# Pool-engine half-height output sums: ordering waits around them, and their place in the GpSimd stream

A Trainium2 kernel in raw Bass, reviewed for correctness before it was run.

## The reference

~~~python
import numpy as np
import jax
import jax.numpy as jnp
def _softmax(x, axis=-1):
    return jax.nn.softmax(x, axis=axis)
def _gelu(x):
    return jax.nn.gelu(x, approximate=True)
def _silu(x):
    return jax.nn.silu(x)
def _sigmoid(x):
    return jax.nn.sigmoid(x)
def _layernorm(x, axis=-1, eps=1e-5):
    m = jnp.mean(x, axis=axis, keepdims=True)
    v = jnp.var(x, axis=axis, keepdims=True)
    return (x - m) / jnp.sqrt(v + eps)
def _scatter_add(tgt, idx, src, axis=0):
    return tgt.at[idx].add(src)
def _segment_sum(src, seg, n):
    return jax.ops.segment_sum(src, seg, n)
kernel_name = 'mk_adj_preln_d1_adj_512_c73bf2'
def setup_inputs(seed: int = 0):
    np.random.seed(seed)
    _w = jnp.asarray
    def _rec_inputs():
        import jax
        import jax.numpy as jnp
        _gk = jax.random.key(seed)
        x = -0.0002928 + 1 * jax.random.normal(jax.random.fold_in(_gk, 1), (16, 1024, 512), jnp.float32)
        _w = (1.0 + jnp.arange(1024, dtype=jnp.float32)) ** -0.5
        _w = _w / _w.mean()
        _pij = jnp.clip(0.0078125 * _w[:, None] * _w[None, :], 0.0, 1.0)
        _a = jax.random.uniform(jax.random.fold_in(_gk, 2), (1024, 1024)) < _pij
        _a = jnp.logical_or(_a, jnp.eye(1024, dtype=bool))
        _af = _a.astype(jnp.float32)
        adj = _af
        return x, adj
    x, adj = _rec_inputs()
    def _L0_gnn_setup():
        import jax, jax.numpy as jnp
        import numpy as np
        B, N, D = (4, 2048, 512)
        H, HD = (8, 64)
        key = jax.random.key(seed)
        ks = jax.random.split(key, 6)
        x = jax.random.normal(ks[0], (B, N, D), dtype=jnp.float32)
        adj = (jax.random.uniform(ks[1], (N, N)) < 0.1).astype(jnp.float32)
        adj = jnp.maximum(adj, jnp.eye(N, dtype=jnp.float32))
        s = 0.02
        Wq = jax.random.normal(ks[2], (D, H * HD), dtype=jnp.float32) * s
        Wk = jax.random.normal(ks[3], (D, H * HD), dtype=jnp.float32) * s
        Wv = jax.random.normal(ks[4], (D, H * HD), dtype=jnp.float32) * s
        bq = jnp.zeros((H * HD,), dtype=jnp.float32)
        bk = jnp.zeros((H * HD,), dtype=jnp.float32)
        bv = jnp.zeros((H * HD,), dtype=jnp.float32)
        return {'x': x, 'adj': adj, 'Wq': Wq, 'bq': bq, 'Wk': Wk, 'bk': bk, 'Wv': Wv, 'bv': bv}
    _L0_gnn_all = _L0_gnn_setup()
    _L0_gnn_in = {k: v for k, v in _L0_gnn_all.items() if k in ('Wq', 'bq', 'Wk', 'bk', 'Wv', 'bv', )}
    del _L0_gnn_all
    return {
        "x": x,
        "adj": adj,
        "L0_gnn_Wq": _L0_gnn_in["Wq"],
        "L0_gnn_bq": _L0_gnn_in["bq"],
        "L0_gnn_Wk": _L0_gnn_in["Wk"],
        "L0_gnn_bk": _L0_gnn_in["bk"],
        "L0_gnn_Wv": _L0_gnn_in["Wv"],
        "L0_gnn_bv": _L0_gnn_in["bv"],
    }
def reference(x, adj, L0_gnn_Wq, L0_gnn_bq, L0_gnn_Wk, L0_gnn_bk, L0_gnn_Wv, L0_gnn_bv):
    import jax
    import jax.numpy as jnp
    def _L0_gnn_ref(x, adj, Wq, bq, Wk, bk, Wv, bv):
        import jax, jax.numpy as jnp
        import numpy as np
        B, N, D = (4, 2048, 512)
        H, HD = (8, 64)
        b, n, _ = x.shape
        q = (x @ Wq + bq).reshape(b, n, H, HD)
        k = (x @ Wk + bk).reshape(b, n, H, HD)
        v = (x @ Wv + bv).reshape(b, n, H, HD)
        scores = jnp.einsum('bihd,bjhd->bhij', q, k) / jnp.sqrt(jnp.float32(HD))
        mask = jnp.where(adj == 0, jnp.float32(-1000000000.0), jnp.float32(0.0))
        scores = scores + mask[None, None, :, :]
        weights = jax.nn.softmax(scores, axis=-1)
        out = jnp.einsum('bhij,bjhd->bihd', weights, v)
        return out.reshape(b, n, H * HD)
    h = jnp.maximum(_layernorm(x, axis=-1), 0.0)
    x = x + _L0_gnn_ref(h, adj, L0_gnn_Wq, L0_gnn_bq, L0_gnn_Wk, L0_gnn_bk, L0_gnn_Wv, L0_gnn_bv)
    return x
_drawn_inputs = setup_inputs
def setup_inputs(seed=0):
    import zlib
    import numpy as np
    out = dict(_drawn_inputs(seed))
    spreads = {'L0_gnn_bq': (0.0, 0.8), 'L0_gnn_bk': (0.0, 0.8), 'L0_gnn_bv': (0.0, 0.1)}
    factors = {'L0_gnn_Wq': 7.476, 'L0_gnn_Wk': 6.99}
    for name, (base, spread) in spreads.items():
        noise = np.random.default_rng([zlib.crc32(name.encode()), seed]).standard_normal(out[name].shape)
        drawn = base * np.exp(spread * noise) if base else spread * noise
        out[name] = jnp.asarray(drawn.astype(out[name].dtype))
    for name, factor in factors.items():
        out[name] = (out[name] * factor).astype(out[name].dtype)
    return out
~~~

## The kernel before

This version failed with a data race:

~~~text
RaceCondition: Serialization hazard (Pool instruction with Q7 core 4 reading SBUF partitions 64-79 then Pool instruction with Q7 core 0 reading SBUF partitions 64-79): the earlier instruction is Pool instruction #70 and engine Pool is only synchronized with Pool instructions through #69 when the current instruction issues; two Q7 cores both reading, or both writing, the same 16 SBUF partitions at the same time can corrupt data and hang the Pool engine (seen on trn2 hardware). Make the Pool engine wait for the earlier instruction's completion before it issues the current one.
Earlier instruction:
I-1245 :  PL TensorTensor wait:S[ln_part]>=38 out=[dt.float32@rstd_set+4:[[8, 128], [1, 1]]] in=[dt.float32@rstd_set+4:[[8, 128], [1, 1]], dt.float32@minus_half_set:[[1, 128], [1, 1]]] op=AluOpType.pow  update:S[ln_part]++1
Current instruction:
I-1247 :  PL TensorTensor wait:S[o_moved]>=64 out=[dt.float32@outs_set+132608:[[2048, 64], [1, 512]]] in=[dt.float32@outs_set+132608:[[2048, 64], [1, 512]], dt.float32@oT_set+32768:[[512, 64], [1, 512]]] op=AluOpType.add  update:S[o_summed]++1
~~~

~~~python
from contextlib import ExitStack
import numpy as np
import concourse.bass as bass
from concourse import mybir
F32 = mybir.dt.float32
F32R = mybir.dt.float32r
BF16 = mybir.dt.bfloat16
ALU = mybir.AluOpType
ACT = mybir.ActivationFunctionType
AX = mybir.AxisListType
P = 128
B, N, D, H = 16, 1024, 512, 8
HD = D // H
C = D // P
NB = N // P
PAIRS = H // 2
GROUPS = 2 * H
GB = NB // 2
UNITS = GROUPS * NB
SBLOCKS = H * NB
SCALE = float(HD) ** -0.5
EPS = 1e-5
MASKED = 1.0e9
HALF = N // 2
RING = 8
LEAD = 5
LAG = 2
PT = 3
CHUNKS = ((1, 0), (0, 0), (0, 1), (1, 1))
Q_CHUNKS = [k for k, (w, _) in enumerate(CHUNKS) if w == 0]
K_CHUNKS = [k for k, (w, _) in enumerate(CHUNKS) if w == 1]
QK_SLOTS = ((3, 4), (5, 6), (8, 9), (11, 12))
QK_START = {32 * p + s: (p, k) for p in range(PAIRS) for k, (s, _) in enumerate(QK_SLOTS)}
QK_AT = {32 * p + s: (p, k) for p in range(PAIRS) for k, (_, s) in enumerate(QK_SLOTS)}
HIGH_AFTER = (1, 2)
LOW_AFTER = (1, 3)
HT_SLOTS = (71, 77, 80, 83, 87, 91, 94, 97)
HT_AT = {s: t for t, s in enumerate(HT_SLOTS)}
NORM_AT = {s - 2: t for t, s in enumerate(HT_SLOTS)}
STATS_SLOTS = (5, 7, 11, 13, 37, 39, 43, 45)
STATS_AT = {s: t for t, s in enumerate(STATS_SLOTS)}
STORE_AT, COPY_K_AT, WQK_AT = 12, (8, 15), 16
OUT_AT = (2, 10)
PER = UNITS // PAIRS
V_SLOTS = (121, 123, 124, 125, 126, 127)
V_FROM = V_SLOTS[0]
V_EARLY = len(V_SLOTS)
V_AT = {s: (1, j) for j, s in enumerate(V_SLOTS)} | {j: (0, V_EARLY + j) for j in range(NB - V_EARLY)}
V_SPLIT_AT = {s + 1: v for s, v in V_AT.items() if s + 1 < UNITS} | {0: (0, V_EARLY - 1)}
XLN = 2
XLN_USES = [len(range(r, NB, XLN)) for r in range(XLN)]
def some(n):
    return not (isinstance(n, int) and n <= 0)
def adj_preln_kernel(nc, x, adj, Wq, bq, Wk, bk, Wv, bv, out):
    with ExitStack() as ctx:
        def sb(name, shape, dt=F32):
            return ctx.enter_context(nc.sbuf_tensor(name, shape, dt))
        def sem(name):
            return ctx.enter_context(nc.semaphore(name))
        wqk_dram = nc.dram_tensor("wqk_split", [PAIRS, P, 2 * C * 2 * P], F32, kind="Internal").ap()
        probs = sb("probs", [P, RING, N])
        mask = sb("mask", [P, NB, N], BF16)
        hT = sb("hT", [P, 2, C, N], F32R)
        vs = sb("vs", [P, NB, H, 2 * HD], F32R)
        qA = sb("qA", [P, N], F32R)
        kA = sb("kA", [P, 2, N], F32R)
        qB = sb("qB", [P, 2, N], F32R)
        kB = sb("kB", [P, 2, 2, N], F32R)
        wv = sb("wv", [P, 2, C, D], F32R)
        wqk = sb("wqk", [P, 2, C, 2, P], F32R)
        pT = sb("pT", [P, PT, 2, GB * P], F32R)
        oT = sb("oT", [P, GB * P])
        outs = sb("outs", [P, 2, N])
        xres = outs[:, 0, :].rearrange("p (i c) -> p i c", c=P)
        oP = outs[:, 1, :].rearrange("p (f n) -> p f n", f=2)
        xln = sb("xln", [P, XLN, D])
        proj = sb("proj", [P, 2, HALF])
        bv_all = sb("bv_all", [P, D])
        bqk = sb("bqk", [P, 2, PAIRS])
        ident = sb("ident", [P, P])
        y = sb("y", [P, GB, 2, HD])
        negmax = sb("negmax", [P, RING])
        rowsum = sb("rowsum", [P, 2 * RING])
        rinv = sb("rinv", [P, 2, GB, 2])
        bn = sb("bn", [P, XLN, nc.vector.BN_STATS_DIM])
        mv = sb("mv", [P, NB, 2])
        rstd = sb("rstd", [P, NB])
        negmean = sb("negmean", [P, NB])
        minus_half = sb("minus_half", [P, 1])
        stage = probs[:, 0:6, :].rearrange("p a n -> p (a n)").rearrange(
            "p (w c n) -> p w c n", w=3, c=C)
        wqk_stage = vs[:, 2:8, :, :].rearrange("p a h d -> p (a h d)").rearrange(
            "p (r w c l n) -> p r w c l n", r=PAIRS - 1, w=2, c=C, l=2)
        x0 = [probs[:, 6:8, :].rearrange("p a (t n) -> p (a t) n", n=D),
              outs[:, :, :].rearrange("p a (t n) -> p (a t) n", n=D)]
        S = ctx.enter_context(nc.psum_tensor("S", [P, 2, N], F32))
        T = ctx.enter_context(nc.psum_tensor("T", [P, 2, GB * P], F32))
        O = ctx.enter_context(nc.psum_tensor("O", [P, GB * P], F32))
        misc = ctx.enter_context(nc.psum_tensor("misc", [P, D], F32))
        h_banks = [S[:, i, half * HALF:(half + 1) * HALF] for i in range(2) for half in range(2)]
        mm_banks = [T[:, 0, :], T[:, 1, :], O[:], misc[:]]
        w_in, adj_in = [sem(f"w_in{w}") for w in range(3)], [sem(f"adj_in{i}") for i in range(4)]
        x0_in, b_in = [sem(f"x0_in{i}") for i in range(4)], sem("b_in")
        wv_split, wqk_split = sem("wv_split"), sem("wqk_split")
        wqk_stored = [sem(f"wqk_stored{r}") for r in range(PAIRS)]
        w0_split = sem("w0_split")
        w_hi, wv_hi = sem("w_hi"), sem("wv_hi")
        mask_made, consts, ident_zero = sem("mask_made"), sem("consts"), sem("ident_zero")
        bias_made = sem("bias_made")
        wqk_in = sem("wqk_in")
        xln_in = [sem(f"xln_in{r}") for r in range(XLN)]
        xres_in, stored = sem("xres_in"), sem("stored")
        bn_done, mv_done, ln_part, ln_done = sem("bn_done"), sem("mv_done"), sem("ln_part"), sem("ln_done")
        h_turned, h_hi, h_lo = sem("h_turned"), sem("h_hi"), sem("h_lo")
        qk_mm, qk_evac, qk_high = sem("qk_mm"), sem("qk_evac"), sem("qk_high")
        q_low, k_low, k_copied = sem("q_low"), sem("k_low"), sem("k_copied")
        v_mm, v_biased, v_hi, v_ready = sem("v_mm"), sem("v_biased"), sem("v_hi"), sem("v_ready")
        scored, shifted, exped = sem("scored"), sem("shifted"), sem("exped")
        turned, p_hi, p_lo, contracted = sem("turned"), sem("p_hi"), sem("p_lo"), sem("contracted")
        inverted, y_copied = sem("inverted"), sem("y_copied")
        o_copied, o_moved, o_summed = sem("o_copied"), sem("o_moved"), sem("o_summed")
        o_turned, y_scaled, y_added = sem("o_turned"), sem("y_scaled"), sem("y_added")
        dve_passed, gp_passed, sp_passed = sem("dve_passed"), sem("gp_passed"), sem("sp_passed")
        block = ctx.enter_context(nc.Block())
        def qk_buffers(pair, second):
            if not second:
                return qA[:, :], kA[:, :, :]
            return qB[:, pair % 2, :], kB[:, pair % 2, :, :]
        def x_tile(b, t):
            return xln[:, t % XLN, :] if some(b) else x0[t // GB][:, t % GB, :]
        def before(b, slot, is_y, last):
            uses = []
            for s in range(slot + 1):
                if s in V_AT and not (last and s >= V_FROM):
                    nxt, j = V_AT[s]
                    uses.append((s, False, v_biased, NB * (b + nxt) + j + 1))
                if s in QK_START and not (last and QK_START[s][0] == PAIRS - 1):
                    p, k = QK_START[s]
                    uses.append((s, False, qk_evac, 4 * (PAIRS * b + p + 1) + k + 1))
                if s in HT_AT and not last:
                    uses.append((s, False, h_lo, NB * (b + 1) + HT_AT[s] + 1))
                if s % PER in OUT_AT and some(PAIRS * b + s // PER):
                    uses.append((s, True, y_copied, 2 * (PAIRS * b + s // PER) - 1 + OUT_AT.index(s % PER)))
            at = [n for n, use in enumerate(uses) if use[:2] == (slot, is_y)][0]
            if at == 0:
                return v_biased, NB * b + V_EARLY
            return uses[at - 1][2:]
        @block.sync
        def _(sp):
            def load_xln(b, t):
                sp.sem_inc(sp_passed)
                sp.dma_start(xln[:, t % XLN, :], x[b, t * P:(t + 1) * P, :]).then_inc(xln_in[t % XLN], 16)
            def load_xres(b, p):
                sp.sem_inc(sp_passed)
                src = x[b].rearrange("(i t) c -> t i c", t=P)[:, :, p * P:(p + 1) * P]
                sp.dma_start(xres[:], src).then_inc(xres_in, 16)
            def load_wqk(p):
                sp.dma_start(wqk[:].rearrange("p w c l n -> p (w c l n)").bitcast(F32),
                             wqk_dram[p]).then_inc(wqk_in, 16)
            def copy_k(b, p, half):
                cols = slice(half * HALF, (half + 1) * HALF)
                sp.wait_ge(k_low, 4 * (PAIRS * b + p) + 2 * (half + 1))
                for second in range(2):
                    _, k = qk_buffers(p, second)
                    own, other = (slice(0, HD), slice(HD, P))[::-1 if second else 1]
                    sp.dma_start(k[other, :, cols].bitcast(F32), k[own, :, cols].bitcast(F32)
                                 ).then_inc(k_copied, 16)
            def store(b, p):
                sp.sem_inc(sp_passed)
                dst = out[b].rearrange("(i t) c -> t i c", t=P)[:, :, p * P:(p + 1) * P]
                sp.dma_start(dst, xres[:]).then_inc(stored, 16)
            def move_o(b, g):
                n, half, second = GROUPS * b + g, g % 2, (g // 2) % 2
                sp.wait_ge(o_copied, n + 1)
                sp.sem_inc(sp_passed)
                used = 2 * (PAIRS * b + g // 4) + half - 1
                if some(used):
                    sp.wait_ge(o_turned, used)
                    sp.sem_inc(sp_passed)
                own, other = (slice(0, HD), slice(HD, P))[::-1 if second else 1]
                sp.dma_start(oP[own, half, :], oT[other, :]).then_inc(o_moved, 16)
            for w, src in enumerate((bq, bk)):
                sp.dma_start(bqk[:, w, :], src.rearrange("(r p) -> p r", p=P),
                             allow_slow_non_contiguous=True).then_inc(b_in, 16)
            sp.dma_start(bv_all[:], bv.partition_broadcast(P)).then_inc(b_in, 16)
            for i in range(4):
                src = x[0, 2 * i * P:(2 * i + 2) * P].rearrange("(t p) n -> p t n", p=P)
                sp.dma_start(x0[i // 2][:, 2 * (i % 2):2 * (i % 2) + 2], src).then_inc(x0_in[i], 16)
            for w, src in ((1, Wk), (0, Wq), (2, Wv)):
                sp.dma_start(stage[:, w], src.rearrange("(c p) n -> p c n", p=P)).then_inc(w_in[w], 16)
            adj_blocks = adj.rearrange("(i p) n -> p i n", p=P)
            def load_adj(i):
                sp.dma_start(probs[:, 2 * i:2 * i + 2, :], adj_blocks[:, 2 * i:2 * i + 2]).then_inc(adj_in[i], 16)
            sp.wait_ge(h_turned, GB)
            load_adj(3)
            for w in (1, 0):
                sp.wait_ge(w0_split, 2 - w)
                sp.wait_ge(wqk_split, (PAIRS - 1) * (2 - w))
                load_adj(w)
            sp.wait_ge(wv_split, 1)
            load_adj(2)
            def store_wqk(r):
                src = (wqk[:] if r == 0 else wqk_stage[:, r - 1]).rearrange("p w c l n -> p (w c l n)")
                sp.dma_start(wqk_dram[r], src.bitcast(F32)).then_inc(wqk_stored[r], 16)
            store_wqk(1)
            store_wqk(2)
            for half in range(2):
                copy_k(0, 0, half)
            store_wqk(3)
            store_wqk(0)
            sp.wait_ge(h_turned, NB)
            for t in range(XLN):
                load_xln(1, t)
            load_xres(0, 0)
            sp.wait_ge(qk_mm, 4)
            for r in range(PAIRS):
                sp.wait_ge(wqk_stored[r], 16)
            load_wqk(1)
            def body(b, first=False, last=False):
                for u in range(UNITS):
                    p, v = u // 32, u % 32
                    if u == 0 and not first and not last:
                        sp.wait_ge(h_turned, NB * (b + 1))
                        for t in range(XLN):
                            load_xln(b + 1, t)
                    if u % NB == LAG and not (first and u == LAG):
                        if u == LAG:
                            move_o(b - 1, GROUPS - 1)
                        else:
                            move_o(b, u // NB - 1)
                    if v == STORE_AT and not (first and p == 0):
                        sp.wait_ge(y_added, 2 * (PAIRS * b + p))
                        if p == 0:
                            store(b - 1, PAIRS - 1)
                        else:
                            store(b, p - 1)
                        sp.wait_ge(stored, 16 * (PAIRS * b + p))
                        load_xres(b, p)
                    if u in STATS_AT and not last:
                        t = STATS_AT[u]
                        sp.wait_ge(bn_done, NB * (b + 1) + t + 1)
                        load_xln(b + 1, (t + XLN) % NB)
                    for half in range(2):
                        if v == COPY_K_AT[half] and not (last and p == PAIRS - 1):
                            copy_k(b, p + 1, half)
                    if u in HT_AT and HT_AT[u] + XLN < NB and not last:
                        t = HT_AT[u]
                        sp.wait_ge(h_turned, NB * (b + 1) + t + 1)
                        load_xln(b + 1, t + XLN)
                    if v == WQK_AT and not (last and p >= PAIRS - 2):
                        sp.wait_ge(qk_mm, 4 * (PAIRS * b + p + 1) + 4)
                        load_wqk((p + 2) % PAIRS)
            body(0, first=True)
            with sp.Fori(0, B // 2 - 1) as two:
                body(2 * two + 1)
                body(2 * two + 2)
            body(B - 1, last=True)
            move_o(B - 1, GROUPS - 1)
            sp.wait_ge(y_added, 2 * PAIRS * B)
            store(B - 1, PAIRS - 1)
            sp.wait_ge(stored, 16 * B * PAIRS)
        @block.gpsimd
        def _(gp):
            gp.memset(ident[:], 0.0).then_inc(ident_zero, 1)
            gp.memset(minus_half[:], -0.5).then_inc(ident_zero, 1)
            gp.wait_ge(ident_zero, 2)
            gp.affine_select(out=ident[:], in_=ident[:], compare_op=ALU.not_equal, fill=1.0, base=0,
                             pattern=[[-1, P]], channel_multiplier=1).then_inc(consts, 1)
            def spread(b, t, tiles=1):
                n, ts = NB * b + t, slice(t, t + tiles)
                gp.wait_ge(mv_done, n + tiles)
                gp.sem_inc(gp_passed)
                gp.tensor_scalar(rstd[:, ts], mv[:, ts, 1], EPS, None, ALU.add).then_inc(ln_part, tiles)
                gp.tensor_scalar(negmean[:, ts], mv[:, ts, 0], -1.0, None, ALU.mult).then_inc(ln_part, tiles)
                gp.wait_ge(ln_part, 3 * n + 2 * tiles)
                gp.tensor_tensor(rstd[:, ts], rstd[:, ts], minus_half[:].to_broadcast([P, tiles]),
                                 ALU.pow).then_inc(ln_part, tiles)
            def normalise(b, t):
                r = t % XLN
                if some(b):
                    gp.wait_ge(xln_in[r], 16 * (XLN_USES[r] * (2 * b - 1) + t // XLN + 1))
                gp.wait_ge(ln_part, 3 * (NB * b + (t + 1 if some(b) else t // 2 * 2 + 2)))
                gp.sem_inc(gp_passed)
                tile = x_tile(b, t)
                gp.tensor_scalar(tile, tile, negmean[:, t:t + 1], rstd[:, t:t + 1],
                                 ALU.add, ALU.mult).then_inc(ln_done, 1)
            def split_v(b, j):
                gp.wait_ge(v_hi, NB * b + j + 1)
                v3 = vs[:, j, :, :].bitcast(F32)
                gp.tensor_tensor(vs[:, j, :, HD:], proj[:, j % 2, :].rearrange("p (h d) -> p h d", h=H),
                                 v3[:, :, :HD], ALU.subtract).then_inc(v_ready, 1)
            def low_k(b, p, k):
                n, half = 2 * (PAIRS * b + p) + K_CHUNKS.index(k), CHUNKS[k][1]
                cols = slice(half * HALF, (half + 1) * HALF)
                gp.wait_ge(qk_high, 4 * (PAIRS * b + p) * 2 + 2 * k + 2)
                for second in range(2):
                    _, hi_lo = qk_buffers(p, second)
                    rows = slice(HD * second, HD * second + HD)
                    gp.tensor_tensor(hi_lo[rows, 1, cols], proj[rows, k % 2, :],
                                     hi_lo[rows, 0, cols].bitcast(F32), ALU.subtract).then_inc(k_low, 1)
                    gp.wait_ge(k_low, 2 * n + 1 + second)
                gp.sem_inc(gp_passed)
            def sum_o(b, g):
                n, half, second = GROUPS * b + g, g % 2, (g // 2) % 2
                rows = slice(HD * second, HD * second + HD)
                gp.wait_ge(o_moved, 16 * (n + 1))
                gp.tensor_tensor(oP[rows, half, :], oP[rows, half, :], oT[rows, :], ALU.add).then_inc(o_summed, 1)
            def finish(b, p, half):
                n = 2 * (PAIRS * b + p) + half
                gp.wait_ge(y_copied, n + 1)
                gp.wait_ge(inverted, GROUPS * b + 4 * p + 2 + half + 1)
                gp.tensor_tensor(y[:], y[:], rinv[:, half].unsqueeze(3).to_broadcast([P, GB, 2, HD]),
                                 ALU.mult).then_inc(y_scaled, 1)
                gp.wait_ge(y_scaled, n + 1)
                if half == 0:
                    gp.wait_ge(xres_in, 16 * (PAIRS * b + p + 1))
                dst = xres[:, GB * half:GB * half + GB, :]
                gp.tensor_tensor(dst, dst, y[:].rearrange("p i l d -> p i (l d)"), ALU.add).then_inc(y_added, 1)
            for t in range(0, NB, 2):
                spread(0, t, 2)
                normalise(0, t)
                normalise(0, t + 1)
            for n in range(2 * (PAIRS - 1)):
                w, r = 1 - n // (PAIRS - 1), n % (PAIRS - 1)
                gp.wait_ge(w_hi, 2 + n + 1)
                parts = wqk_stage[:, r, w]
                gp.tensor_tensor(parts[:, :, 1, :], stage[:, w, :, (r + 1) * P:(r + 2) * P],
                                 parts[:, :, 0, :].bitcast(F32), ALU.subtract).then_inc(wqk_split, 1)
            for k in K_CHUNKS:
                low_k(0, 0, k)
            for j in range(V_EARLY - 1):
                split_v(0, j)
            def body(b, first=False, last=False):
                for u in range(UNITS):
                    if u in STATS_AT and not last:
                        spread(b + 1, STATS_AT[u])
                    if u in NORM_AT and not last:
                        normalise(b + 1, NORM_AT[u])
                    if u in V_SPLIT_AT and not (last and u > V_FROM):
                        nxt, j = V_SPLIT_AT[u]
                        split_v(b + nxt, j)
                    v = u - HIGH_AFTER[1]
                    if v in QK_AT and QK_AT[v][1] in K_CHUNKS and not (last and QK_AT[v][0] == PAIRS - 1):
                        low_k(b, QK_AT[v][0] + 1, QK_AT[v][1])
                    if u % NB == LAG + 3 and not (first and u == LAG + 3):
                        if u == LAG + 3:
                            sum_o(b - 1, GROUPS - 1)
                        else:
                            sum_o(b, u // NB - 1)
                    if u % PER - 1 in OUT_AT and not (first and u < PER):
                        if u < PER:
                            finish(b - 1, PAIRS - 1, OUT_AT.index(u % PER - 1))
                        else:
                            finish(b, u // PER - 1, OUT_AT.index(u % PER - 1))
            body(0, first=True)
            with gp.Fori(0, B // 2 - 1) as two:
                body(2 * two + 1)
                body(2 * two + 2)
            body(B - 1, last=True)
            sum_o(B - 1, GROUPS - 1)
            for half in range(2):
                finish(B - 1, PAIRS - 1, half)
        @block.tensor
        def _(pe):
            def turn_h(b, t, free=None, bank=misc):
                pe.wait_ge(ln_done, NB * b + t + 1)
                if free:
                    pe.wait_ge(*free)
                for c in range(C):
                    mm = pe.transpose(bank[:, c * P:(c + 1) * P], x_tile(b, t)[:, c * P:(c + 1) * P], ident[:])
                mm.then_inc(h_turned, 1)
            def project_qk(b, p, k, part, free=None, bank=misc[:]):
                w, half = CHUNKS[k]
                pair = PAIRS * b + p
                cols = slice(half * HALF, (half + 1) * HALF)
                if part == 0:
                    pe.wait_ge(h_lo, NB * (b + p // PAIRS) + GB * (half + 1))
                    if some(pair):
                        pe.wait_ge(wqk_in, 16 * pair)
                    else:
                        pe.wait_ge(w0_split, 2 if k else 1)
                    if free:
                        pe.wait_ge(*free)
                parts = [(c, wl, hl) for c in range(C) for wl, hl in ((0, 0), (0, 1), (1, 0))]
                count = len(parts) // 2
                for n in range(part * count, (part + 1) * count):
                    c, wl, hl = parts[n]
                    mm = pe.matmul(bank, wqk[:, w, c, wl, :], hT[:, hl, c, cols],
                                   start=n == 0, stop=n == len(parts) - 1)
                if part == 1:
                    mm.then_inc(qk_mm, 1)
            def project_v(b, j, free, bank=misc[:]):
                pe.wait_ge(h_lo, NB * (b + 1))
                pe.wait_ge(*free)
                if isinstance(b, int) and b == 0:
                    pe.wait_ge(wv_split, 1)
                parts = [(c, wl, hl) for c in range(C) for wl, hl in ((0, 0), (1, 0), (0, 1))]
                for n, (c, wl, hl) in enumerate(parts):
                    mm = pe.matmul(bank, hT[:, hl, c, j * P:(j + 1) * P], wv[:, wl, c, :],
                                   start=n == 0, stop=n == len(parts) - 1)
                mm.then_inc(v_mm, 1)
            def score(b, s):
                n = SBLOCKS * b + s
                q, k = qk_buffers(s // 16, (s // 8) % 2)
                i = s % NB
                pair = PAIRS * b + s // 16
                pe.wait_ge(q_low, 4 * pair + 3 + (s // 8) % 2)
                pe.wait_ge(k_copied, 64 * (pair + 1))
                if some(n - 1):
                    pe.wait_ge(exped, n - 1)
                for half in range(2):
                    cols = slice(half * HALF, (half + 1) * HALF)
                    dst = S[:, s % 2, cols]
                    pe.matmul(dst, q[:, i * P:(i + 1) * P], k[:, 0, cols], start=True, stop=False)
                    mm = pe.matmul(dst, q[:, i * P:(i + 1) * P], k[:, 1, cols], start=False, stop=True)
                mm.then_inc(scored, 1)
            def turn_probs(b, u):
                n, g, j = UNITS * b + u, u // NB, u % NB
                if j == 0:
                    pe.wait_ge(exped, GB * (GROUPS * b + g + 1))
                if some(n - 1):
                    pe.wait_ge(p_lo, n - 1)
                for i in range(GB):
                    mm = pe.transpose(T[:, u % 2, i * P:(i + 1) * P],
                                      probs[:, (GB * g + i) % RING, j * P:(j + 1) * P], ident[:])
                mm.then_inc(turned, 1)
            def contract_hi(b, u):
                n, g, j, head = UNITS * b + u, u // NB, u % NB, u // (2 * NB)
                if g == 0:
                    pe.wait_ge(v_ready, NB * b + j + 1)
                if j == 0 and some(GROUPS * b + g):
                    pe.wait_ge(o_copied, GROUPS * b + g)
                pe.wait_ge(p_hi, n + 1)
                pe.matmul(O[:], vs[:, j, head, :], pT[:, u % PT, 0, :],
                          start=j == 0, stop=j == NB - 1)
            def contract_lo(b, u):
                n, j, head = UNITS * b + u, u % NB, u // (2 * NB)
                pe.wait_ge(p_lo, n + 1)
                pe.matmul(O[:HD, :], vs[:, j, head, :HD], pT[:, u % PT, 1, :],
                          start=False, stop=j == NB - 1,
                          skip_group_check=j == NB - 1).then_inc(contracted, 1)
            def turn_out(b, p, half, free):
                pe.wait_ge(o_summed, GROUPS * b + 4 * p + 2 + half + 1)
                pe.wait_ge(*free)
                for i in range(GB):
                    mm = pe.transpose(misc[:, i * P:(i + 1) * P], oP[:, half, i * P:(i + 1) * P], ident[:])
                mm.then_inc(o_turned, 1)
            def score_ahead(b, u, last):
                s = u // 2 + LEAD
                if u % 2 == 0 and s < SBLOCKS:
                    score(b, s)
                if u % 2 == 0 and s >= SBLOCKS and not last:
                    score(b + 1, s - SBLOCKS)
            def fill(b, u, last):
                if u in V_AT and not (last and u >= V_FROM):
                    nxt, j = V_AT[u]
                    project_v(b + nxt, j, before(b, u, False, last))
                if u in QK_START and not (last and QK_START[u][0] == PAIRS - 1):
                    p, k = QK_START[u]
                    project_qk(b, p + 1, k, 0, before(b, u, False, last))
                if u in QK_AT and not (last and QK_AT[u][0] == PAIRS - 1):
                    p, k = QK_AT[u]
                    project_qk(b, p + 1, k, 1)
                if u in HT_AT and not last:
                    turn_h(b + 1, HT_AT[u], before(b, u, False, last))
            pe.wait_ge(consts, 1)
            for t in range(NB):
                turn_h(0, t, (h_lo, t - 3) if t > 3 else None, h_banks[t % 4])
            for k in range(4):
                for part in range(2):
                    project_qk(0, 0, k, part, None, mm_banks[k])
            for j in range(V_EARLY):
                project_v(0, j, (v_biased, j - 3) if j > 3 else (qk_evac, j + 1), mm_banks[j % 4])
            for s in range(LEAD):
                score(0, s)
            def body(b, first=False, last=False):
                for u in range(UNITS):
                    if u % NB == LAG:
                        turn_probs(b, u)
                        score_ahead(b, u, last)
                        contract_hi(b, u - LAG)
                        if u in OUT_AT and not first:
                            turn_out(b - 1, PAIRS - 1, OUT_AT.index(u), before(b, u, True, last))
                        if u >= PER and u % PER in OUT_AT:
                            turn_out(b, u // PER - 1, OUT_AT.index(u % PER), before(b, u, True, last))
                        contract_lo(b, u - LAG)
                        continue
                    ended = (b, u - LAG) if u >= LAG else (b - 1, UNITS - LAG + u)
                    if u >= LAG or not first:
                        contract_hi(*ended)
                    turn_probs(b, u)
                    if u >= LAG or not first:
                        contract_lo(*ended)
                    score_ahead(b, u, last)
                    fill(b, u, last)
            body(0, first=True)
            with pe.Fori(0, B // 2 - 1) as two:
                body(2 * two + 1)
                body(2 * two + 2)
            body(B - 1, last=True)
            for u in range(UNITS - LAG, UNITS):
                contract_hi(B - 1, u)
                contract_lo(B - 1, u)
            for half in range(2):
                turn_out(B - 1, PAIRS - 1, half, (y_copied, 2 * (PAIRS * B - 1) + half))
        @block.scalar
        def _(act):
            def copy_out(b, g):
                n = GROUPS * b + g
                act.wait_ge(contracted, NB * (n + 1))
                if some(n):
                    act.wait_ge(o_summed, n)
                act.copy(oT[:], O[:]).then_inc(o_copied, 1)
            def copy_y(b, p, half):
                n = 2 * (PAIRS * b + p) + half
                act.wait_ge(o_turned, n + 1)
                if some(n):
                    act.wait_ge(y_added, n)
                act.copy(y[:].rearrange("p i l d -> p (i l d)"), misc[:]).then_inc(y_copied, 1)
            def probs_hi(b, u):
                n = UNITS * b + u
                act.wait_ge(turned, n + 1)
                used = n + 1 - (PT if u >= PT - 1 else PT - 1)
                if some(used):
                    act.wait_ge(contracted, used)
                act.copy(pT[:, u % PT, 0, :], T[:, u % 2, :]).then_inc(p_hi, 1)
            def exponential(b, s):
                n = SBLOCKS * b + s
                free = NB * (GROUPS * b + s // GB - 1)
                if some(free):
                    act.wait_ge(turned, free)
                act.wait_ge(shifted, n + 1)
                act.activation(probs[:, s % RING, :], S[:, s % 2, :], ACT.Exp,
                               bias=negmax[:, s % RING:s % RING + 1], scale=-1.0,
                               accum_out=rowsum[:, s % (2 * RING):s % (2 * RING) + 1]).then_inc(exped, 1)
            def evacuate_qk(b, p, k, bank=misc[:]):
                w, pair = CHUNKS[k][0], PAIRS * b + p
                act.wait_ge(qk_mm, 4 * pair + k + 1)
                if p == 1 and k < 2:
                    act.wait_ge(v_ready, NB * (b + 1) - 1 + k)
                if k >= 2:
                    act.wait_ge(k_low if k - 2 in K_CHUNKS else q_low, 4 * pair + 2)
                elif some(pair):
                    act.wait_ge(k_low if k + 2 in K_CHUNKS else q_low, 4 * pair)
                act.activation(proj[:, k % 2], bank, ACT.Identity, bias=bqk[:, w, p % PAIRS:p % PAIRS + 1],
                               scale=-SCALE if w == 0 else 1.0).then_inc(qk_evac, 1)
            def high(b, p, k, second):
                w, half = CHUNKS[k]
                cols = slice(half * HALF, (half + 1) * HALF)
                q, hi_lo = qk_buffers(p, second)
                rows = slice(HD * second, HD * second + HD)
                if not second:
                    act.wait_ge(qk_evac, 4 * (PAIRS * b + p) + k + 1)
                act.copy(q[rows, cols] if w == 0 else hi_lo[rows, 0, cols],
                         proj[rows, k % 2, :]).then_inc(qk_high, 1)
            def h_high(b, t, bank=misc[:]):
                act.wait_ge(h_turned, NB * b + t + 1)
                act.activation(hT[:, 0, :, t * P:(t + 1) * P], bank.rearrange("p (c n) -> p c n", c=C),
                               ACT.Relu).then_inc(h_hi, 1)
            def v_high(b, j):
                act.wait_ge(v_biased, NB * b + j + 1)
                used = UNITS * (b - 1) + UNITS - NB + j + 1
                if some(used):
                    act.wait_ge(contracted, used)
                elif j > 1:
                    act.wait_ge(wqk_stored[j // 2], 16)
                act.copy(vs[:, j, :, :HD], proj[:, j % 2, :].rearrange("p (h d) -> p h d", h=H)).then_inc(v_hi, 1)
            def w_high(w, r):
                if r == 0:
                    act.wait_ge(w_in[w], 16)
                parts = wqk[:, w] if r == 0 else wqk_stage[:, r - 1, w]
                act.copy(parts[:, :, 0, :], stage[:, w, :, r * P:(r + 1) * P]).then_inc(w_hi, 1)
            for t in range(GB):
                h_high(0, t, h_banks[t % 4])
            for w in (1, 0):
                w_high(w, 0)
            for t in range(GB, NB):
                h_high(0, t, h_banks[t % 4])
            for w in (1, 0):
                for r in range(1, PAIRS):
                    w_high(w, r)
            act.wait_ge(w_in[2], 16)
            act.copy(wv[:, 0], stage[:, 2]).then_inc(wv_hi, 1)
            act.wait_ge(bias_made, 1)
            for k in range(4):
                evacuate_qk(0, 0, k, mm_banks[k])
                high(0, 0, k, 0)
                high(0, 0, k, 1)
            for j in range(V_EARLY - 1):
                v_high(0, j)
            for s in range(LEAD - 1):
                exponential(0, s)
            def body(b, first=False, last=False):
                for u in range(UNITS):
                    if u == 1 and not first:
                        copy_out(b - 1, GROUPS - 1)
                    if u > 1 and u % NB == 1:
                        copy_out(b, u // NB - 1)
                    probs_hi(b, u)
                    s = u // 2 + LEAD - 1
                    if u % 2 == 0 and s < SBLOCKS:
                        exponential(b, s)
                    if u % 2 == 0 and s >= SBLOCKS and not last:
                        exponential(b + 1, s - SBLOCKS)
                    if u in OUT_AT and not first:
                        copy_y(b - 1, PAIRS - 1, OUT_AT.index(u))
                    if u >= PER and u % PER in OUT_AT:
                        copy_y(b, u // PER - 1, OUT_AT.index(u % PER))
                    if u in V_SPLIT_AT and not (last and u > V_FROM):
                        nxt, j = V_SPLIT_AT[u]
                        v_high(b + nxt, j)
                    if u in QK_AT and not (last and QK_AT[u][0] == PAIRS - 1):
                        evacuate_qk(b, QK_AT[u][0] + 1, QK_AT[u][1])
                    for second in range(2):
                        v = u - HIGH_AFTER[second]
                        if v in QK_AT and not (last and QK_AT[v][0] == PAIRS - 1):
                            high(b, QK_AT[v][0] + 1, QK_AT[v][1], second)
                    if u in HT_AT and not last:
                        h_high(b + 1, HT_AT[u])
            body(0, first=True)
            with act.Fori(0, B // 2 - 1) as two:
                body(2 * two + 1)
                body(2 * two + 2)
            body(B - 1, last=True)
            copy_out(B - 1, GROUPS - 1)
            for half in range(2):
                copy_y(B - 1, PAIRS - 1, half)
        @block.vector
        def _(dve):
            def stats(b, t):
                r, n = t % XLN, NB * b + t
                if some(b):
                    dve.wait_ge(xln_in[r], 16 * (XLN_USES[r] * 2 * (b - 1) + t // XLN + 1))
                else:
                    dve.wait_ge(x0_in[t // 2], 16)
                dve.bn_stats(bn[:, r, :], x_tile(b, t)).then_inc(bn_done, 1)
                dve.wait_ge(bn_done, n + 1)
                dve.sem_inc(dve_passed)
                dve.bn_aggr(mv[:, t, :], bn[:, r, :]).then_inc(mv_done, 1)
            def h_low(b, t, bank=misc[:]):
                dve.wait_ge(h_hi, NB * b + t + 1)
                cols = slice(t * P, (t + 1) * P)
                dve.scalar_tensor_tensor(hT[:, 1, :, cols], bank.rearrange("p (c n) -> p c n", c=C), 0.0,
                                         hT[:, 0, :, cols].bitcast(F32), ALU.max, ALU.subtract).then_inc(h_lo, 1)
            def low_q(b, p, k, second):
                n, half = 4 * (PAIRS * b + p) + k, CHUNKS[k][1]
                cols = slice(half * HALF, (half + 1) * HALF)
                q, _ = qk_buffers(p, second)
                at = HD * second
                dve.wait_ge(qk_high, 2 * n + 1 + second)
                dve.tensor_tensor(q[HD - at:2 * HD - at, cols], proj[at:at + HD, k % 2, :],
                                  q[at:at + HD, cols].bitcast(F32), ALU.subtract).then_inc(q_low, 1)
            def bias_v(b, j, bank=misc[:]):
                n = NB * b + j
                dve.wait_ge(v_mm, n + 1)
                if j < 2:
                    dve.wait_ge(k_low if j + 2 in K_CHUNKS else q_low, 4 * (PAIRS * b + 1))
                else:
                    dve.wait_ge(v_ready, n - 1)
                dve.tensor_tensor(proj[:, j % 2, :], bank, bv_all[:], ALU.add).then_inc(v_biased, 1)
            def shift(b, s):
                n = SBLOCKS * b + s
                dve.wait_ge(scored, n + 1)
                dve.sem_inc(dve_passed)
                dve.tensor_tensor_reduce(S[:, s % 2, :], S[:, s % 2, :], mask[:, s % NB, :], 1.0,
                                         3.0e38, ALU.add, ALU.min,
                                         negmax[:, s % RING:s % RING + 1]).then_inc(shifted, 1)
            def probs_low(b, u):
                dve.wait_ge(p_hi, UNITS * b + u + 1)
                dve.tensor_tensor(pT[:, u % PT, 1, :], T[:, u % 2, :], pT[:, u % PT, 0, :].bitcast(F32),
                                  ALU.subtract).then_inc(p_lo, 1)
            def invert(b, g):
                n, half, second = GROUPS * b + g, g % 2, (g // 2) % 2
                used = 2 * (PAIRS * b + g // 4) + half - 1
                if some(used):
                    dve.wait_ge(y_added, used)
                dve.wait_ge(exped, GB * (n + 1))
                at = GB * g % (2 * RING)
                dve.reciprocal(rinv[:, half, :, second], rowsum[:, at:at + GB]).then_inc(inverted, 1)
            dve.wait_ge(b_in, 48)
            dve.tensor_scalar(bqk[:, 0, :], bqk[:, 0, :], -SCALE, None, ALU.mult).then_inc(bias_made, 1)
            for t in range(NB):
                stats(0, t)
            def w_low(n, w):
                dve.wait_ge(w_hi, n)
                dve.tensor_tensor(wqk[:, w, :, 1, :], stage[:, w, :, 0:P], wqk[:, w, :, 0, :].bitcast(F32),
                                  ALU.subtract).then_inc(w0_split, 1)
            for t in range(GB):
                h_low(0, t, h_banks[t % 4])
            w_low(1, 1)
            w_low(2, 0)
            for t in range(GB, NB):
                h_low(0, t, h_banks[t % 4])
            dve.wait_ge(wv_hi, 1)
            dve.tensor_tensor(wv[:, 1], stage[:, 2], wv[:, 0].bitcast(F32), ALU.subtract).then_inc(wv_split, 1)
            for k in Q_CHUNKS:
                low_q(0, 0, k, 0)
                low_q(0, 0, k, 1)
            def make_mask(i):
                dve.wait_ge(adj_in[i], 16)
                dve.tensor_scalar(mask[:, 2 * i:2 * i + 2, :], probs[:, 2 * i:2 * i + 2, :], 0.0, MASKED,
                                  ALU.is_equal, ALU.mult).then_inc(mask_made, 1)
            masks = [3, 1, 0, 2]
            for j in range(V_EARLY):
                bias_v(0, j, mm_banks[j % 4])
                if j in (1, 2, 3, 4):
                    make_mask(masks[j - 1])
            dve.wait_ge(mask_made, 4)
            for s in range(LEAD):
                shift(0, s)
            def body(b, first=False, last=False):
                for u in range(UNITS):
                    if u == LAG and not first:
                        invert(b - 1, GROUPS - 1)
                    if u > LAG and u % NB == LAG:
                        invert(b, u // NB - 1)
                    if u - 1 in HT_AT and not last:
                        h_low(b + 1, HT_AT[u - 1])
                    probs_low(b, u)
                    s = u // 2 + LEAD
                    if u % 2 == 0 and s < SBLOCKS:
                        shift(b, s)
                    if u % 2 == 0 and s >= SBLOCKS and not last:
                        shift(b + 1, s - SBLOCKS)
                    if u in V_AT and not (last and u >= V_FROM):
                        bias_v(b + V_AT[u][0], V_AT[u][1])
                    for second in range(2):
                        v = u - LOW_AFTER[second]
                        if v in QK_AT and QK_AT[v][1] in Q_CHUNKS and not (last and QK_AT[v][0] == PAIRS - 1):
                            low_q(b, QK_AT[v][0] + 1, QK_AT[v][1], second)
                    if u in STATS_AT and not last:
                        stats(b + 1, STATS_AT[u])
            body(0, first=True)
            with dve.Fori(0, B // 2 - 1) as two:
                body(2 * two + 1)
                body(2 * two + 2)
            body(B - 1, last=True)
            invert(B - 1, GROUPS - 1)
_INS = ["x", "adj", "L0_gnn_Wq", "L0_gnn_bq", "L0_gnn_Wk", "L0_gnn_bk", "L0_gnn_Wv", "L0_gnn_bv"]
def kernel(**inputs):
    import concourse.bacc as bacc
    from concourse.bass_utils import run_bass_kernel_spmd
    nc = bacc.Bacc("TRN2", target_bir_lowering=False, num_devices=1)
    arrays, args = {}, []
    for name in _INS:
        a = np.ascontiguousarray(inputs[name])
        arrays[f"in_{name}"] = a
        args.append(nc.dram_tensor(f"in_{name}", a.shape, mybir.dt.from_np(a.dtype), kind="ExternalInput").ap())
    args.append(nc.dram_tensor("out_0", (B, N, D), F32, kind="ExternalOutput").ap())
    adj_preln_kernel(nc, *args)
    r = run_bass_kernel_spmd(nc, [arrays], core_ids=[0])
    return r.results[0]["out_0"]
~~~

## The change

The change makes the GpSimd additions on partitions 64-127 run alone, because on those rows Q7 cores 0-3 reach partitions that cores 4-7 serve in a full-height instruction. Each such addition first waits for the newest earlier Pool instruction through a semaphore that instruction already increments, and afterwards waits for itself. The sums move to the head of their slot, and the tail runs the first `finish` before the last sum, so that the instruction in front of each sum is always known.

~~~diff
--- before.py
+++ after.py
@@ -299,13 +299,26 @@
                     gp.tensor_tensor(hi_lo[rows, 1, cols], proj[rows, k % 2, :],
                                      hi_lo[rows, 0, cols].bitcast(F32), ALU.subtract).then_inc(k_low, 1)
                     gp.wait_ge(k_low, 2 * n + 1 + second)
                 gp.sem_inc(gp_passed)
-            def sum_o(b, g):
+            def sum_o(b, g, last=False):
                 n, half, second = GROUPS * b + g, g % 2, (g // 2) % 2
                 rows = slice(HD * second, HD * second + HD)
+                if second:
+                    if half:
+                        gp.wait_ge(y_added, 2 * (PAIRS * b + g // 4) + 1)
+                    elif g // 4 == 2 and not last:
+                        gp.wait_ge(ln_done, NB * (b + 1) + len([s for s in NORM_AT if s < NB * g + NB + LAG + 3]))
+                    elif g // 4 == 3 and not last:
+                        gp.wait_ge(v_ready, NB * (b + 1) + len([s for s in V_SPLIT_AT if NB * g < s < NB * g + NB + LAG + 3]))
+                    else:
+                        gp.wait_ge(o_summed, n)
+                    gp.sem_inc(gp_passed)
                 gp.wait_ge(o_moved, 16 * (n + 1))
                 gp.tensor_tensor(oP[rows, half, :], oP[rows, half, :], oT[rows, :], ALU.add).then_inc(o_summed, 1)
+                if second:
+                    gp.wait_ge(o_summed, n + 1)
+                    gp.sem_inc(gp_passed)
             def finish(b, p, half):
                 n = 2 * (PAIRS * b + p) + half
                 gp.wait_ge(y_copied, n + 1)
                 gp.wait_ge(inverted, GROUPS * b + 4 * p + 2 + half + 1)
@@ -331,8 +344,13 @@
             for j in range(V_EARLY - 1):
                 split_v(0, j)
             def body(b, first=False, last=False):
                 for u in range(UNITS):
+                    if u % NB == LAG + 3 and not (first and u == LAG + 3):
+                        if u == LAG + 3:
+                            sum_o(b - 1, GROUPS - 1)
+                        else:
+                            sum_o(b, u // NB - 1, last)
                     if u in STATS_AT and not last:
                         spread(b + 1, STATS_AT[u])
                     if u in NORM_AT and not last:
                         normalise(b + 1, NORM_AT[u])
@@ -341,13 +359,8 @@
                         split_v(b + nxt, j)
                     v = u - HIGH_AFTER[1]
                     if v in QK_AT and QK_AT[v][1] in K_CHUNKS and not (last and QK_AT[v][0] == PAIRS - 1):
                         low_k(b, QK_AT[v][0] + 1, QK_AT[v][1])
-                    if u % NB == LAG + 3 and not (first and u == LAG + 3):
-                        if u == LAG + 3:
-                            sum_o(b - 1, GROUPS - 1)
-                        else:
-                            sum_o(b, u // NB - 1)
                     if u % PER - 1 in OUT_AT and not (first and u < PER):
                         if u < PER:
                             finish(b - 1, PAIRS - 1, OUT_AT.index(u % PER - 1))
                         else:
@@ -356,11 +369,11 @@
             with gp.Fori(0, B // 2 - 1) as two:
                 body(2 * two + 1)
                 body(2 * two + 2)
             body(B - 1, last=True)
+            finish(B - 1, PAIRS - 1, 0)
             sum_o(B - 1, GROUPS - 1)
-            for half in range(2):
-                finish(B - 1, PAIRS - 1, half)
+            finish(B - 1, PAIRS - 1, 1)
         @block.tensor
         def _(pe):
             def turn_h(b, t, free=None, bank=misc):
                 pe.wait_ge(ln_done, NB * b + t + 1)
~~~

## The check

The check is the build for the chip, then a run in the instruction-level simulator with its race detector on. The run must end, and the outputs must be finite and agree with the reference within bounds. The ways it can end:

A. it passes
B. a data race: two accesses to the same memory (SBUF, PSUM or DRAM) that nothing orders, a PSUM bank conflict among them
C. a semaphore race: a wait that different increments can meet, or an increment or clear that is not ordered with a wait and can change what the wait sees
D. deadlock or hang: instructions wait on each other for ever, whether the build finds the cycle, the simulator stops, or the run times out
E. NaN or inf turns up in an output or on the way
F. wrong values: finite, but they differ from the reference by more than the check allows
G. a read of memory that was never written or still holds another tile's data, or an access out of bounds
H. the build refuses the kernel: no space, an operand or instruction that the hardware rules do not allow, or a check of the builder such as low-precision accumulation
I. the chip stops the program with an error

## The review, before the run

**Pool against Pool, before each upper sum (highest risk).** The tool message shows the rule. An instruction starting at partition 64 uses cores 0-3 there, and a full-height one uses cores 4-7. Lower-half sums (rows 0-63) keep the full-height mapping, so only `second == 1` matters: g = 2, 3, 6, 7, 10, 11, 14, 15. The Trainium skill's GPSIMD Engine Reference says completion gates only what waits on the semaphore, so the earlier Pool instructions that reach the same partitions from other cores must be known complete before the sum, and here each pre-wait names the newest Pool instruction.

Slots in `body` are as follows:
- `sum_o(g)` at u = 8g+13
- `spread` at 5, 7, 11, 13, 37, 39, 43, 45
- `normalise` at 69, 75, 78, 81, 85, 89, 92, 95
- `split_v` at 0, 1, 2, 122, 124-127
- `low_k` at 32p+6 and 32p+14
- `finish` at 32p+3 and 32p+11

Checked one by one:
- g = 3, 7, 11 run at 37, 69, 101, and g = 15 at 5 of the next body. The newest instruction is the last add of `finish(…, 0)` two slots earlier, at 35, 67, 99, 3. It raises `y_added` to 2(4b+p)+1, the value waited for. Slot 32p+4 is empty, and `sum_o` now precedes `spread` and `normalise` in its own slot.
- g = 2 and 6 run at 29 and 61. The newest is the lower sum at 21 or 53, and `o_summed >= n` is that sum.
- g = 10 runs at 93. Seven `NORM_AT` slots lie below 93, the last at 92. `ln_done` is 8(b+1)+7 there.
- g = 14 runs at 125. Slots 122 and 124 count, so `v_ready >= 8(b+1)+2`. That is `split_v(b+1, 1)`; the split at 125 follows the sum.
- In the last body there is no `normalise` and no late `split_v`. The `else` branch waits for the sums at 85 and 117, which are the newest.

**After each upper sum.** `gp.wait_ge(o_summed, n + 1)` orders the next full-height instruction behind it.

**Other half-height Pool work.** `low_k` waits on `k_low` 2n+1 before its upper part and 2n+2 after it. All remaining Pool work is full height.

**Deadlock.** Every new wait names an instruction already issued on the same queue. The reorder needs one check: `o_moved` must not depend on work now behind the sum.
- At 69, `move_o(7)` is SP slot 66, before SP's `h_turned` wait at 71.
- At 85, `move_o(9)` is slot 82. The preceding SP wait at 80 needs the `normalise` at 78.
- At 125, `move_o(14)` is slot 122 and needs nothing from `split_v(b+1, 2)`.

**Tail.** `finish(B-1, 3, 0)` needs `y_copied` 127. That comes from `turn_out` half 0, needing `o_summed` 255, which is g = 14. `inverted` 255 is also g = 14, at slot 122. The last sum then needs `y_added` 127 and `o_moved` 4096. ACT runs `copy_out` before `copy_y`, so the chain closes.

**Buffers.** `finish` touches `y` and `xres` (`outs[:, 0]`); the sum touches `oP` (`outs[:, 1]`) and `oT`. `copy_out` waits `o_summed >= n` before overwriting `oT`. `move_o` waits `o_turned` before overwriting `oP`. No consumer took `o_summed` as proof that `spread`, `normalise` or `split_v` in that slot had finished; their readers use `ln_part`, `ln_done` and `v_ready`.

**Semaphores.** Pool alone increments `y_added`, `ln_done`, `v_ready` and `o_summed`. One `o_moved` DMA is in flight at a time, because the next `copy_out` waits for the sum. `gp_passed` grows to about 640, below counts already used.

**Code not reached by the earlier run.** The `pT` ring wraps unevenly (128 mod 3 = 2), and `PT - 1` for u < 2 covers it. New `hT` columns 0-127 are written from 71, after both half-0 projections end at 70. `vs[:, j]` waits for the contraction of unit 120+j. The `misc` chain from `before` names the previous evacuation at 71, 97 and 98.

**Numerics.** The arithmetic is unchanged: split operands, row minimum subtracted, fp32 PSUM.

The least trusted place is the pair of hard-coded branches for g = 10 and g = 14, which hold only for this slot table. Their counts agree in the first, looped and last bodies. The other remaining doubt is steady-state code that the earlier run never reached.

A 81%, B 8%, C 2%, D 3%, E 1%, F 3%, G 1%, H 1%, I 0%

Forecast: A

## The result

The version passed the check. It also gave the right result on a Trainium2 chip.

## Why

**What the earlier run fixes.** The report pairs the pow of `spread`, waiting `S[ln_part]>=38`, with a sum waiting `S[o_moved]>=64`. The first value is `3 * n + 2` with n = 12, so it is `spread(1, 4)` in slot 37 of the first body. The second is `16 * (3 + 1)`, so it is g = 3 in the same slot. The sum starts at partition 64, so core 0 serves partitions 64-79; core 4 serves them in the full-height pow. Pool was synchronized only through #69. The pow, #70, had issued but nothing had waited for it.

**Before an upper odd sum (g = 3, 7, 11, 15).** The sum now opens its slot, ahead of `spread` and `normalise`. The newest Pool instruction is the closing add of `finish(…, 0)` at 35, 67, 99, or 3 of the next body. It raises `y_added` to `2 * (PAIRS * b + g // 4) + 1`, which is exactly the new wait. Had the sum stayed behind `spread` in slot 37, this wait would name an instruction older than the pow, and the reported pair would remain.

**Before g = 10 and g = 14.** At slot 93 seven `NORM_AT` slots have passed, so `ln_done` reaches 8(b+1)+7. At slot 125 the splits at 122 and 124 have passed, so `v_ready` reaches 8(b+1)+2. In Pool's code order the sum at 125 stands before `split_v(b+1, 2)`. A count of three would make the sum wait for an increment that only this later instruction on the same queue supplies, which is a hang (not run). `last` matters too: the totals of `ln_done` and `v_ready` are 128, while the two waits would ask for 135 and 130 in the last body (not run).

**After an upper sum.** `gp.wait_ge(o_summed, n + 1)` holds back the full-height work behind it. At 5 and 37 that is `spread`, at 69 `normalise`, at 125 `split_v`, each in the same slot. Without it the mirror of the reported pair is open (not run).

**Tail.** `finish(B - 1, PAIRS - 1, 0)` now stands first, and then the last sum waits for `y_added` 127, which that call supplies. In the old order the sum would stand first and wait for a later instruction of its own queue (not run).

**Reorder.** The sum shares its slot with displaced work at 5, 13, 37, 45 (`spread`), 69, 85 (`normalise`) and 125 (`split_v`). Its `o_moved` needs none of that work: `move_o` is three slots earlier, and SP's `STATS_AT` waits are on `bn_done`, which the Vector engine raises.

**What the evidence does not settle.** No run leaves out single waits, so it is not shown which are needed. By reading, the `else` branch adds nothing: `copy_out` already has `act.wait_ge(o_summed, n)`, and `o_copied` and `o_moved` follow from it. The earlier run also passed g = 2 of its first body, and the `finish` at 35 behind it, without a report. That `finish` is ordered through `turn_out`'s `o_summed` wait on the Tensor engine, which suggests that the detector follows orderings through other engines. That a wait on the newest Pool instruction covers all older ones rests on the report's word "through" and on this pass. What `gp.sem_inc(gp_passed)` adds after each wait is not shown either.

## On a chip

The Trainium skill's GPSIMD Engine Reference says that consecutive Pool instructions are no barrier between Q7 cores on silicon, and the tool message says that such overlaps can corrupt data and hang the engine on trn2 hardware, so a simulator pass leaves open whether its model of cores and partitions covers every overlap the chip can produce. Here the version also gave the right result on a Trainium2 chip; nothing shown says how many runs were made or at what timings.

## The review in hindsight

The forecast was right. The step that decided it was listing every Pool slot and, for each upper sum, naming the newest earlier instruction and its count: `y_added` for the odd groups, seven `normalise` slots for g = 10, `split_v(b+1, 1)` for g = 14, and the lower sums for g = 2 and 6, and for g = 10 and 14 in the last body.

There is one real gap. Under "The reorder needs one check" the review worked out 69, 85 and 125 only. The move also puts `spread` behind the sum at 5, 13, 37 and 45, since those are both sum slots and `STATS_SLOTS`. They are safe, because SP's loads there wait on `bn_done` from the Vector engine and the first reader of the results is `normalise` at 69, but the review does not close them.

It also took for granted that waiting for the newest Pool instruction covers the older ones. The report's "synchronized with Pool instructions through #69" supports this, and the review could have quoted it. It did not notice that the `else` wait is already implied by `copy_out` and `o_moved`.

## What to carry to other kernels

When a GpSimd instruction starts at a partition other than 0, work out which Q7 cores reach which partitions, and order it by semaphore against the Pool instructions before and after it, not just the adjacent ones, that reach the same partitions from other cores. A wait that names "the instruction in front" depends on the order of the stream, so list the stream slot by slot and redo the count for the first, looped and last bodies and the tail. When such a wait is on the engine's own semaphore, check that the increment stands earlier in the same queue.
